# A change to a kernel

A Trainium2 kernel in raw Bass. Each change is traced through the code before it is run; then its result is given, and at the end why.

## The inputs

From the reference program:

~~~python
kernel_name = 'mk_conv_preact_d4_conv_nchw2048_r4_1588b6'
~~~

The reference program's inputs, by name, type and shape:

~~~text
x: float32 [4, 512, 16, 32]
L0_conv_gate_w: float32 [8, 512]
L0_conv_w1: float32 [8, 1024, 512]
L0_conv_w2: float32 [8, 512, 1024]
L0_conv_w3: float32 [8, 1024, 512]
L1_conv_w3: float32 [512, 1, 3]
L1_conv_w7: float32 [512, 1, 7]
L1_conv_w15: float32 [512, 1, 15]
L1_conv_w_mix: float32 [32, 96]
L2_conv_w3: float32 [512, 1, 3]
L2_conv_w7: float32 [512, 1, 7]
L2_conv_w15: float32 [512, 1, 15]
L2_conv_w_mix: float32 [32, 96]
L3_conv_w3: float32 [512, 1, 3]
L3_conv_w7: float32 [512, 1, 7]
L3_conv_w15: float32 [512, 1, 15]
L3_conv_w_mix: float32 [32, 96]
~~~

## The kernel

This version passes the check below. Parts that the changes do not touch are left out, as marked.

~~~python
import concourse.bass as bass
from concourse import mybir
from contextlib import ExitStack
from dataclasses import dataclass
P = 128
BATCH, SEQ, D, F, E = 4, 512, 512, 1024, 8
QUARTERS = SEQ // P
TILES = BATCH * QUARTERS
TOKENS = BATCH * SEQ
TOP_K = 2
KD = D // P
KF = F // P
# ... lines 13 to 19 left out
GATE_AT, GATE_WIDTH = 24, 56
# ... lines 21 to 24 left out
FREE = 1
LAYERS, HEADS, HD = 3, 16, 32
SCALES = (3, 7, 15)
GROUPS = D // HD
COLS = SEQ
SPAN = GROUP_LANES
SPANS = COLS // SPAN
GROUP_SIZE = GROUP * D
PAIR = 2
LEAD = 4
SCALE_AT = (0, (SCALES[0] + 8) * HD, (SCALES[0] + SCALES[1] + 16) * HD)
# ... lines 36 to 41 stand in the diff
    return (SCALES[s] + 1) // QUARTERS + 1
def head_units(h):
    return [divmod(3 * h + m, GROUPS) for m in range(3)]
def head_shared(h):
# ... lines 46 to 62 left out
def head_windows(h):
    return sum(n for _, _, n in head_parts(h)) + 2
HEAD_ORDER = (11, 12, 6, 13, 14, 15, 10, 7, 8, 9, 0, 1, 2, 3, 4, 5)
# ... lines 66 to 70 left out
TASKS = [(l, h, pair) for l in range(LAYERS) for h, pair in LAYER_ORDER]
PIECES = [(j, pair) for pair in range(2) for j in range(1, 7)] + [(j, None) for j in (11, 12, 7, 8, 9, 10, 13, 14, 15, 0)]
HALVES = 6
def same_batches(pair, other):
    return pair is None or other is None or pair == other
PIECE_OF = {(j, pair): max(i for i, (group, part) in enumerate(PIECES) if group == j and same_batches(part, pair))
            for j in range(GROUPS) for pair in (0, 1, None)}
EARLY_AT = {PIECE_OF[11, None]: range(1), PIECE_OF[12, None]: range(1, 3), PIECE_OF[10, None]: range(3, EARLY)}
def last_use(l, i):
    j, pair = PIECES[i]
    return max(n for n, (layer, h, part) in enumerate(TASKS)
               if layer == l and same_batches(part, pair) and any(group == j for _, group in head_units(h)))
RING = 36
RING_PLACE = {11: 0, 12: 14, 6: 28, 13: 0, 14: 14, 15: 0, 10: 14, 7: 28, 8: 0, 9: 16, 0: 8, 1: 24, 2: 0, 3: 14, 4: 19, 5: 28}
HEAD_SEQUENCE = [(l, h) for l in range(LAYERS) for h in HEAD_ORDER]
RING_AFTER, RING_COUNT = [], []
for _i, (_l, _h) in enumerate(HEAD_SEQUENCE):
    _at = RING_PLACE[_h]
    _old = [(_layer, _head) for _layer, _head in HEAD_SEQUENCE[:_i]
            if RING_PLACE[_head] < _at + head_windows(_h) and _at < RING_PLACE[_head] + head_windows(_head)]
    RING_AFTER.append(max((_n + 1 for _n, (_layer, _head, _) in enumerate(TASKS) if (_layer, _head) in _old), default=None))
# ... lines 92 to 95 left out
SINGLE_SLOT = {h: i % SINGLES for i, h in enumerate(HEAD_ORDER)}
SHARES = ((1, 0), (2, 0), (1, 1), (2, 1), (4, None), (5, None), (7, None), (3, None), (6, None), (0, None))
SHARE_OF = {(t, pair): max(i for i, (tile, part) in enumerate(SHARES) if tile == t and same_batches(part, pair))
            for t in range(GROUPS // 2) for pair in (0, 1, None)}
def share_first(i):
    tile, pair = SHARES[i]
    return next(n for n, (h, part) in enumerate(LAYER_ORDER) if head_tile(h) == tile and same_batches(part, pair))
def single_free(n):
    _, h, pair = TASKS[n]
    return max((m + 1 for m, (_, head, part) in enumerate(TASKS[:n])
                if SINGLE_SLOT[head] == SINGLE_SLOT[h] and same_batches(part, pair)), default=None)
def slot_free(l, i):
    tile, pair = SHARES[i]
    first = l * LAYER_TASKS + share_first(i)
    return max((n + 1 for n, (_, h, part) in enumerate(TASKS[:first])
                if TILE_SLOT[head_tile(h)] == TILE_SLOT[tile] and same_batches(part, pair)), default=None)
BANKS = 5
# ... lines 113 to 115 left out
REDUCTIONS = ((8, range(11, 16), None), (12, range(6, 11), None), (15, range(0, 3), None),
              (17, range(3, 5), 0), (18, range(5, 6), 0), (20, range(3, 5), 1), (21, range(5, 6), 1))
PARTS = len(REDUCTIONS)
PART_END = (5, 7)
# ... lines 120 to 125 stand in the diff
         (6, 1): (19,), (6, 2): (20, 21)}
STORES = ((9, 11, 16, range(BATCH)), (13, 6, 11, range(BATCH)), (19, 0, 6, range(PAIR)),
          (19, 0, 3, range(PAIR, BATCH)), (22, 3, 6, range(PAIR, BATCH)))
def build(nc, x, gate_wT, w13T, w2T, taps, mixT, out):
    f32, f32r, i32, u32 = mybir.dt.float32, mybir.dt.float32r, mybir.dt.int32, mybir.dt.uint32
    ALU, ACT, AX = mybir.AluOpType, mybir.ActivationFunctionType, mybir.AxisListType
    acc = nc.dram_tensor("acc", [TOKENS + P, D], f32).ap()
    filters = nc.dram_tensor("filters", [QUARTERS, HD, ROW_OF_FILTERS], f32).ap()
    with ExitStack() as ctx:
        def sb(name, shape, dt=f32):
            return ctx.enter_context(nc.sbuf_tensor(name, shape, dt))
        def sem(name):
            return ctx.enter_context(nc.semaphore(name))
        ident = sb("ident", [P, P])
        group_mean = sb("group_mean", [P, P])
        whole = sb("whole", [P, P])
        y_row = sb("y_row", [P, D])
# ... lines 143 to 146 left out
        lasting = Lasting(ident, group_mean, whole, y_row, to_row, put, row_value, table, sem("filters_out"), sem("up_done"),
                          sem("down_done"), sem("w13_ok"), sem("w2_ok"), sem("added"), sem("sp_passed"), sem("pair_end_ok"))
        block = ctx.enter_context(nc.Block(name="layers"))
        experts_part(nc, block, ctx, x, gate_wT, w13T, w2T, acc, taps, mixT, filters, lasting)
        conv_part(nc, block, ctx, acc, out, filters, lasting)
@dataclass
class Lasting:
    ident: object
# ... lines 155 to 161 left out
    filters_out: object
    up_done: object
    down_done: object
    w13_ok: object
    w2_ok: object
    added: object
    sp_passed: object
# ... lines 169 to 171 left out
def wait_apart(eng, semaphore, value, counter):
    eng.wait_ge(semaphore, value)
    eng.sem_inc(counter, 1)
def experts_part(nc, block, lasting_ctx, x, gate_wT, w13T, w2T, acc, taps, mixT, filters, lasting):
    f32, f32r, i32, u32 = mybir.dt.float32, mybir.dt.float32r, mybir.dt.int32, mybir.dt.uint32
    ALU, ACT, AX = mybir.AluOpType, mybir.ActivationFunctionType, mybir.AxisListType
    ident, group_mean, y_row, to_row, put, row_value, table = (
        lasting.ident, lasting.group_mean, lasting.y_row, lasting.to_row, lasting.put, lasting.row_value, lasting.table)
    filters_out, up_done, down_done, w13_ok, w2_ok, added, sp_passed = (
# ... lines 181 to 185 left out
    with ExitStack() as ctx:
        def sb(name, shape, dt=f32):
            return ctx.enter_context(nc.sbuf_tensor(name, shape, dt))
        def ps(name, shape):
            return ctx.enter_context(nc.psum_tensor(name, shape, f32))
        def sem(name):
            return lasting_ctx.enter_context(nc.semaphore(name))
# ... lines 193 to 227 left out
        filter_sb = late_rows[:, 0:4 * LAGS].rearrange("p (i s n) -> p i s n", i=2, s=2)
        taps_sb = late_rows[:, 4 * LAGS:4 * LAGS + CHUNKS * sum(SCALES)].rearrange("p (c k) -> p c k", c=CHUNKS)
        mix_at = 4 * LAGS + CHUNKS * sum(SCALES)
        mix_sb = late_rows[:, mix_at:mix_at + CHUNKS * 3 * HD].rearrange("p (c s d) -> p c s d", c=CHUNKS, s=3)
# ... lines 232 to 276 left out
        y_ps = ps("y_ps", [P, 512])
# ... lines 278 to 317 left out
        w13_in = [sem(f"w13_in{k}") for k in range(KD)]
# ... lines 319 to 330 left out
        y_ok = sem("y_ok")
# ... lines 332 to 337 left out
        product_ok = sem("product_ok")
        filter_hi_ok = sem("filter_hi_ok")
        filter_ok = sem("filter_ok")
        def first_bank(n):
            return y_ps if n == 2 else hT_ps[:, n * HALF:(n + 1) * HALF, :].rearrange("p k n -> p (k n)")
        def by_group(q):
            return filters[q, :, q * HD:q * HD + CHUNKS * P // HD * 2 * LAGS].rearrange("r (a n) -> r a n", n=2 * LAGS)
        def load_w13(eng, e, k):
            eng.dma_start(w13_raw[:, k], w13T[bass.ds(e, 1), k].rearrange("o p t n -> (o p) t n"))\
               .then_inc(w13_in[k], 16)
        def load_w2(eng, e, half):
            k = slice(half * KF // 2, (half + 1) * KF // 2)
            eng.dma_start(w2_raw[:, k], w2T[bass.ds(e, 1), :, k].rearrange("o p t n -> (o p) t n"))\
               .then_inc(w2_in[half], 16)
        def later_blocks(eng, new_expert, body, after_first):
            eng.wait_ge(table_ready, 1)
            last = last_block_of(eng, table, 0)
            with eng.If(last > FIRST_BLOCKS - 1):
                with eng.Fori(FIRST_BLOCKS, last + 1) as g:
                    body(0, g, False)
            with eng.Fori(1, E) as e:
# ... lines 359 to 363 left out
                with eng.If(last > first):
# ... lines 365 to 367 left out
        def _(sp):
            for b in range(BATCH):
                sp.dma_start(rows[:, b * QUARTERS:(b + 1) * QUARTERS, 0:D], x_rows[b]).then_inc(x_in[b], 16)
            for k in range(KD):
                load_w13(sp, 0, k)
            sp.wait_ge(gate_done, BATCH)
            sp.wait_ge(row_in, 16)
            for half in range(2):
                load_w2(sp, 0, half)
            for b in range(BATCH):
                sp.wait_ge(normed, b + 1)
                sp.dma_start(normal_rows[b], rows[:, b * QUARTERS:(b + 1) * QUARTERS, 0:D]).then_inc(normal_out, 16)
            sp.wait_ge(normal_out, 16 * BATCH)
            sp.dma_start(taps_sb, taps).then_inc(taps_in, 16)
            sp.dma_start(mix_sb, mixT).then_inc(taps_in, 16)
            sp.wait_ge(values_done, 1)
            with sp.Fori(1, E) as e:
                for k in range(KD):
                    sp.wait_ge(w13_ok, (e - 1) * KD + k + 1)
                    if k >= 2:
                        sp.wait_ge(w13_in[k - 2], 16 * (e + 1))
                    load_w13(sp, e, k)
                for half in range(2):
# ... lines 391 to 401 stand in the diff
            def step(ins):
                steps[0] += 1
                ins.then_inc(pool_step, 1)
                pool.wait_ge(pool_step, steps[0])
            step(nc.gpsimd.memset(ident[:, :], 0.0))
            step(nc.gpsimd.affine_select(out=ident[:, :], in_=ident[:, :], compare_op=ALU.not_equal, fill=1.0,
                                         base=0, pattern=[[-1, P]], channel_multiplier=1))
            nc.gpsimd.memset(lasting.whole[:, :], 1.0 / GROUP_SIZE).then_inc(consts, 1)
# ... lines 410 to 438 left out
            def gather(row, source):
                pool.indirect_dma_start(
                    out=block_row[:, :], out_offset=None, in_=source,
                    in_offset=bass.IndirectOffsetOnAxis(row.bitcast(u32), 0)).then_inc(row_in, 16)
            def fetch_rows(g):
                at = slice(g, g + 1) if isinstance(g, int) else bass.ds(g, 1)
                nc.gpsimd.tensor_copy(fetch[:, :], from_row[:, at]).then_inc(fetch_ok, 1)
                wait_apart(pool, fetch_ok, g - (FIRST_BLOCKS - 1), passed)
                gather(fetch[:, 0:1], normal)
            def add_block(g):
                pool.wait_ge(acc_ready, 16)
                wait_apart(pool, added, 16 * (g + 1), y_free)
                nc.gpsimd.tensor_copy(put[:, :], to_row[:, bass.ds(g + 1, 1)]).then_inc(put_ok, 1)
                wait_apart(pool, put_ok, g + 1, passed)
                wait_apart(pool, y_ok, g + 1 + FREE, passed)
# ... lines 454 to 489 left out
        def _(act):
            act.sem_inc(y_ok, FREE)
            act.dma_start(gate_sb[:, :, :], gate_wT).then_inc(gate_in, 16)
            def copy_gate_xT(b):
                for k in range(KD):
                    act.wait_ge(gxT_ps, KD * b + k + 1)
                    nc.scalar.activation(gate_xT[b][:, k, :], gate_banks[k], ACT.Copy).then_inc(gxT_sb, 1)
            act.wait_ge(pool_step, 2)
            nc.scalar.activation(spread[:, 1, 0:1], ident[:, 0:1], ACT.Sqrt)
# ... lines 499 to 501 left out
            nc.scalar.activation(logits_T[:, :], xT_ps[:, :], ACT.Copy).then_inc(logits_T_ok, 1)
            act.wait_ge(rooted, 1)
            nc.scalar.activation(spread[:, 1, :], spread[:, 0, :], ACT.Sqrt).then_inc(rooted, 1)
            def split_w13(e, g0, chunks=range(KD)):
                for k in chunks:
                    act.wait_ge(w13_in[k], 16 * (e + 1))
                    if not isinstance(e, int):
                        act.wait_ge(up_done, g0 * KD + (k + 1 - KD))
                    nc.scalar.activation(w13_hi[:, k], w13_raw[:, k], ACT.Copy).then_inc(w13_hi_ok, 1)
            def split_w2(e, g0):
                if not isinstance(e, int):
                    act.wait_ge(down_done, g0 + FREE)
                for half in range(2):
                    act.wait_ge(w2_in[half], 16 * (e + 1))
                    k = slice(half * KF // 2, (half + 1) * KF // 2)
                    nc.scalar.activation(w2_hi[:, k], w2_raw[:, k], ACT.Copy).then_inc(w2_hi_ok, 1)
# ... lines 518 to 526 stand in the diff
            def hT_high(g):
                act.wait_ge(hT_done, g + 1)
                act.wait_ge(down_done, g + FREE)
                nc.scalar.activation(hT_hi[:, :, :], hT_ps[:, :, :], ACT.Copy).then_inc(hT_hi_ok, 1)
            def weigh_y(g):
                act.wait_ge(down_done, g + 1 + FREE)
                act.wait_ge(y_free, g + 1)
                nc.scalar.activation(y_row[:, :], y_ps[:, :], ACT.Copy,
                                     scale=row_value[:, bass.ds(g + 1, 1)]).then_inc(y_ok, 1)
            def silu_of(g):
                act.wait_ge(up_done, KD * (g + 1))
# ... lines 538 to 540 left out
            def normalise(b):
                act.wait_ge(scales_ok, 1)
                r = rows[:, b * QUARTERS:(b + 1) * QUARTERS, 0:D]
# ... lines 544 to 568 left out
            act.wait_ge(down_done, 1 + FREE)
            act.wait_ge(added, 16)
            nc.scalar.activation(y_row[:, :], y_ps[:, :], ACT.Copy).then_inc(y_taken, 1)
# ... lines 572 to 574 left out
            for i in range(2):
                nc.scalar.activation(filter_sb[:, i, 1].rearrange("p (a d) -> p a d", d=HD),
                                     lasting.whole[:, None, 0:HD].to_broadcast([P, LAGS // HD, HD]), ACT.Copy, scale=0.0).then_inc(filter_zero, 1)
            act.wait_ge(values_ok, 1)
            act.wait_ge(y_taken, 1)
            nc.scalar.activation(y_row[:, :], y_row[:, :], ACT.Copy, scale=row_value[:, 1:2]).then_inc(y_ok, 1)
# ... lines 581 to 587 left out
        def _(dve):
# ... lines 589 to 604 left out
            dve.sem_inc(filters_out, FILTERS_FREE)
            dve.wait_ge(consts, 1)
            nc.vector.tensor_reduce(pick_expert[:, :], ident[:, :].rearrange("p (k e) -> p e k", k=KD), axis=AX.X, op=ALU.add).then_inc(pick_expert_ok, 1)
# ... lines 608 to 620 left out
            nc.vector.tensor_tensor(dev[:, 1, :], dev[:, 0, :], dev[:, 0, :], ALU.mult).then_inc(centred, 1)
# ... lines 622 to 642 left out
            nc.vector.scalar_tensor_tensor(spread[:, 2, :], gmv[:, :, 0], -1.0, lane_stats[:, :, 1], ALU.mult, ALU.mult).then_inc(scales_ok, 1)
# ... lines 644 to 648 left out
            def first_places(n, quarters):
# ... lines 650 to 653 left out
                nc.vector.tensor_tensor(first_place[:, n % 2, t], first_slot_row[:, n, None, :].to_broadcast(wide),
                                        first_slot[:, t, None].to_broadcast(wide), ALU.is_equal).then_inc(first_place_ok, len(quarters))
# ... lines 656 to 661 left out
            def normalise_rows(n):
                dve.wait_ge(row_in, 16 * (n + 1))
                flush()
                nc.vector.tensor_scalar(block_row[:, :], block_row[:, :], row_stats[:, n, 2:3], row_stats[:, n, 3:4],
                                        ALU.subtract, ALU.mult).then_inc(row_normed, 1)
# ... lines 667 to 669 left out
            def xT_low(g):
                dve.wait_ge(xT_hi_ok, g + 1)
                nc.vector.tensor_tensor(xT_lo[:, :, :].rearrange("p a n -> p (a n)"), xT_ps[:, :],
                                        xT_hi[:, :, :].rearrange("p a n -> p (a n)").bitcast(f32), ALU.subtract).then_inc(xT_ok, 1)
            def hT_low(g):
                dve.wait_ge(hT_hi_ok, g + 1)
                nc.vector.tensor_tensor(hT_lo[:, :, :], hT_ps[:, :, :], hT_hi[:, :, :].bitcast(f32),
                                        ALU.subtract).then_inc(hT_ok, 1)
            def hide(g):
# ... lines 679 to 681 left out
                nc.vector.tensor_tensor(hidden[:, :].rearrange("p (a n) -> p a n", a=2),
                                        silu[:, :].rearrange("p (a n) -> p a n", a=2), up_ps[:, :, :],
                                        ALU.mult).then_inc(hidden_ok, 1)
            def split_w2(e, g0):
                for half in range(2):
                    dve.wait_ge(w2_hi_ok, 2 * e + (half + 1))
                    k = slice(half * KF // 2, (half + 1) * KF // 2)
                    nc.vector.tensor_tensor(w2_lo[:, k], w2_raw[:, k], w2_hi[:, k].bitcast(f32),
                                            ALU.subtract).then_inc(w2_ok, 1)
# ... lines 691 to 698 left out
            first_low(0, slice(1, 2)).then_inc(w13_ok, 1)
            xT_low(0)
            first_low(1).then_inc(w13_ok, 1)
            take_first(1)
            first_low(2).then_inc(w13_ok, 1)
            first_low(3).then_inc(w13_ok, 1)
# ... lines 705 to 721 left out
            nc.vector.tensor_tensor(best[:, 2, :].rearrange("p (b q) -> p b q", q=QUARTERS), best[:, 2, :].rearrange("p (b q) -> p b q", q=QUARTERS),
                                    lane_stats[:, :, 1:2].to_broadcast([P, BATCH, QUARTERS]), ALU.mult).then_inc(gap_ready, 1)
# ... lines 724 to 751 left out
            step(nc.vector.tensor_tensor(slot[:, :, :], running[:, :, :].rearrange("p e i -> p i e"),
                                         y_ps[:, 0:P].rearrange("p (i e) -> p i e", e=E), ALU.subtract))
            step(nc.vector.tensor_tensor(both_slots, slot[:, None, :, :].to_broadcast([P, TOP_K, TILES, E]), both_picks, ALU.mult))
# ... lines 755 to 758 left out
            step(nc.vector.tensor_tensor(slot_base[:, :, :], best[:, 6:8, :], slot_low[:, :, :], ALU.subtract))
            nc.vector.tensor_scalar(table[0:1, 0:E], nblocks[0:1, 1, :], 1.0, None, ALU.subtract).then_inc(table_ready, 1)
# ... lines 761 to 763 left out
            def find_block(j):
                step(nc.vector.tensor_tensor(at_block[j], block_row_at[:, None, :].to_broadcast(wide),
                                             slot_base[:, j, :, None].to_broadcast(wide), ALU.is_equal))
                count(nc.vector.tensor_tensor(found_block[:, j, :, 0, :], at_block[j], ids[:, :, None].to_broadcast(wide), ALU.mult))
            def find_place(j):
                count(nc.vector.tensor_tensor(place[:, j], slot_row[:, None, :].to_broadcast([P, TILES, P]),
                                              slot_low[:, j, :, None].to_broadcast([P, TILES, P]), ALU.is_equal))
            def expand_weights(j):
                for v in range(PARTS_OF_WEIGHT):
                    last = nc.vector.tensor_tensor(found_block[:, j, :, 1 + v, :], at_block[j],
                                                   weight_part[:, v, j, :, None].bitcast(f32).to_broadcast(wide), ALU.mult)
# ... lines 775 to 782 left out
            def take_targets():
                step(nc.vector.tensor_scalar(no_row[:, :], row_id[:, :], 0.0, None, ALU.is_equal))
                step(nc.vector.tensor_scalar(no_row[:, :], no_row[:, :], pad_id[:, :], None, ALU.mult))
                count(nc.vector.scalar_tensor_tensor(to_row[:, 1:1 + COLUMNS], row_id[:, :], -1.0, no_row[:, :], ALU.add, ALU.add))
            def take_pair_end():
                step(nc.vector.tensor_reduce(pair_end[0:1, :], pair_over[0:1, :, :], axis=AX.X, op=ALU.add))
                step(nc.vector.tensor_scalar(pair_end[0:1, :], pair_end[0:1, :], nblocks[0:1, 2, E - 1:E], None, ALU.add))
                nc.vector.tensor_scalar(table[0:1, E:E + PAIR], pair_end[0:1, :], 1.0, 16.0, ALU.add, ALU.mult).then_inc(pair_end_ok, 1)
# ... lines 791 to 793 left out
                                        xT_ps[:, 2 * COLUMNS:3 * COLUMNS], ALU.add).then_inc(values_ok, 1)
            def split_w13(e, g0, chunks=range(KD)):
                for k in chunks:
                    dve.wait_ge(w13_hi_ok, KD * e + (k + 1))
# ... lines 798 to 820 stand in the diff
                xT_low(g + 1)
            find_block(0)
            find_place(0)
            weigh_picks()
# ... lines 825 to 844 left out
        def _(pe):
            whole = lasting.whole[:, :]
            pe.sem_inc(down_done, FREE)
            pe.wait_ge(pool_step, 2)
            def keep_clock(n):
                for _ in range(n):
                    nc.tensor.matmul(gate_ps[:, 0, 0:256], ident[:, :], rows[:, TILES - 1, 0:256], start=True, stop=True)
            def transpose_batch(b):
                pe.wait_ge(x_in[b], 16)
                for k in range(KD):
                    if b:
                        pe.wait_ge(gxT_sb, KD * (b - 1) + k + 1)
                    for q in range(QUARTERS):
                        last = nc.tensor.transpose(gate_banks[k][:, q * P:(q + 1) * P],
                                                   rows[:, b * QUARTERS + q, k * P:(k + 1) * P], ident[:, :])
                    last.then_inc(gxT_ps, 1)
            def gate_product(b):
                at = GATE_AT - b * E
                for k in range(KD):
                    pe.wait_ge(gxT_sb, KD * b + k + 1)
                    last = nc.tensor.matmul(xT_ps[k * HD:(k + 1) * HD, :], gate_sb[:, k, at:at + HD], gate_xT[b][:, k, :],
# ... lines 866 to 924 left out
            def down(g, w2_count, taken=False):
                if not taken:
                    pe.wait_ge(y_ok, g + FREE)
# ... lines 928 to 935 left out
                last.then_inc(down_done, 1)
# ... lines 937 to 947 left out
            def first_up_chunk(k):
                pe.wait_ge(w13_hi_ok, k + 1)
                up_group(k, xT_hi, w13_hi)
                pe.wait_ge(w13_ok, k + 1)
# ... lines 952 to 959 left out
            def body(e, g, first):
                pe.wait_ge(xT_ok, g + 1)
                for k in range(KD):
                    pe.wait_ge(w13_ok, KD * e + (k + 1))
# ... lines 964 to 1001 left out
def conv_part(nc, block, lasting_ctx, acc, out, filters, lasting):
    f32, f32r = mybir.dt.float32, mybir.dt.float32r
    ALU, ACT, AX = mybir.AluOpType, mybir.ActivationFunctionType, mybir.AxisListType
    ident, group_mean, whole, filters_out, table = lasting.ident, lasting.group_mean, lasting.whole, lasting.filters_out, lasting.table
    acc_rows = acc[0:TOKENS, :].rearrange("(b p q) n -> b p q n", p=P, q=QUARTERS)
    out_rows = out.rearrange("b (p q) h w -> b p q (h w)", q=QUARTERS)
    phase_rows = filters.rearrange("q r n -> (q r) n")
    begin = (QUARTERS - 1) * HD
    filter_rows = phase_rows[:, begin:begin + CHUNKS * P // HD * 2 * LAGS].rearrange("p (j n) -> p j n", n=LAGS)
    with ExitStack() as ctx:
        def sb(name, shape, dt=f32):
            return ctx.enter_context(nc.sbuf_tensor(name, shape, dt))
        def ps(name, shape):
            return ctx.enter_context(nc.psum_tensor(name, shape, f32))
# ... lines 1016 to 1024 stand in the diff
        squares = rowed[:, 0:PAIR].rearrange("p b q n -> p (b q) n")[:, 0:SQUARES]
        partial = [sb(f"partial{i}", [P, 2, SPANS]) for i in range(2)]
        mean = sb("mean_c", [P, SPANS])
        msq = sb("msq_c", [P, SPANS])
# ... lines 1029 to 1035 left out
        lane_dev2 = sb("lane_dev2", [P, PAIR])
        lane_var = sb("lane_var", [P, PAIR])
        lane_std = sb("lane_std", [P, PAIR])
        lane_rstd = sb("lane_rstd", [P, BATCH])
# ... lines 1040 to 1046 stand in the diff
        single_ok = sem("single_ok")
        lane_step = sem("lane_step")
        lane_stat = sem("lane_stat")
        lane_root = sem("lane_root")
        spread = sem("spread")
        first_ok = sem("first_ok")
# ... lines 1053 to 1068 left out
        def columns(pair):
            return slice(0, COLS) if pair is None else slice(pair * COLS // 2, (pair + 1) * COLS // 2)
        def spans(pair):
            return slice(0, SPANS) if pair is None else slice(pair * SPANS // 2, (pair + 1) * SPANS // 2)
        def batches(pair):
            return range(BATCH) if pair is None else range(PAIR * pair, PAIR * (pair + 1))
        def over_spans(t, pair):
            n = SPANS if pair is None else SPANS // 2
            return t[:, spans(pair), None].to_broadcast([P, n, SPAN])
        def by_span(t):
            return t.rearrange("p (g f) -> p g f", f=SPAN)
        def split_of(j, part, pair):
            if pair is None:
                return split[:, j, part, :, LEAD:LEAD + P, :].rearrange("p a n c -> p a c n")
            return split[:, j, part, pair, LEAD:LEAD + P, :].rearrange("p n c -> p c n")
        def by_batch(t, pair):
            if pair is None:
                return t.rearrange("p (a c n) -> p a c n", a=PAIR, n=P)
            return t.rearrange("p (c n) -> p c n", n=P)
        def by_token(t, pair):
            if pair is None:
                return t.rearrange("p (a n c) -> p a c n", a=PAIR, n=P)
            return t.rearrange("p (n c) -> p c n", n=P)
        def moving(t, pair, back):
            if pair is None:
                return t[:, :, LEAD - back:LEAD - back + P, :].rearrange("p a n c -> p a (n c)")
            return t[:, pair, LEAD - back:LEAD - back + P, :].rearrange("p n c -> p (n c)")
# ... lines 1096 to 1102 stand in the diff
                    sp.wait_ge(head_done, RING_AFTER[i])
                for s, j0, n, taken, count in head_runs(h):
                    at, width = (RING_PLACE[h] + taken) * 2 * P, count * P
                    sp.dma_start(ring[:, at:at + 2 * n * width].bitcast(f32).rearrange("p (a n) -> p a n", n=width),
                                 filter_rows[:, 2 * (l * GROUPS + j0):2 * (l * GROUPS + j0 + n), SCALE_AT[s]:SCALE_AT[s] + width]).then_inc(ring_in[h], 16)
                at = (RING_PLACE[h] + head_windows(h) - 2) * 2 * P
                for half, m in zip((1, 0), head_shared(h)):
                    s, j, count = head_parts(h)[m]
                    begin = SCALE_AT[s] + count * P
                    sp.dma_start(ring[half * P // 2:(half + 1) * P // 2, at:at + 2 * P].bitcast(f32).rearrange("p (a n) -> p a n", n=P),
                                 filter_rows[P // 2:P, 2 * (l * GROUPS + j):2 * (l * GROUPS + j + 1), begin:begin + P]).then_inc(ring_in[h], 16)
                at += 2 * P
                s, j, count = head_parts(h)[head_single(h)]
                begin = SCALE_AT[s] + count * P
                sp.dma_start(ring[:, at + P:at + 2 * P].bitcast(f32), filter_rows[:, 2 * (l * GROUPS + j) + 1, begin:begin + P]).then_inc(ring_in[h], 16)
# ... lines 1118 to 1139 stand in the diff
                sp.wait_ge(placed, tasks)
                for b in bs:
                    sp.dma_start(out_rows[b, :, :, first * HD:end * HD], rowed[:, b, :, first * HD:end * HD]).then_inc(stored, 16)
                    stores += 1
            sp.wait_ge(stored, 16 * stores)
        @block.gpsimd
        def _(pool):
            def both_parts(t, pair):
                if pair is None:
                    return t[:, :, :, LEAD:LEAD + P, :].rearrange("p v a n c -> p v a (n c)")
                return t[:, :, pair, LEAD:LEAD + P, :].rearrange("p v n c -> p v (n c)")
            def share(l, i):
# ... lines 1152 to 1156 left out
                if slot_free(l, i) is not None:
                    pool.wait_ge(head_done, slot_free(l, i))
                for half, j in ((1, 2 * tile), (0, 2 * tile + 1)):
                    nc.gpsimd.tensor_copy(both_parts(shared[half * P // 2:(half + 1) * P // 2, slot], pair),
                                          both_parts(split[P // 2:P, j], pair).bitcast(f32)).then_inc(shared_ok, 1)
            def tail(n):
                l, h, pair = TASKS[n]
                at = SINGLE_SLOT[h]
# ... lines 1165 to 1167 left out
                if single_free(n) is not None:
                    pool.wait_ge(head_done, single_free(n))
                nc.gpsimd.tensor_copy(moving(single[P // 2:P, at], pair, 0),
                                      moving(split[P // 2:P, j, 0], pair, 0).bitcast(f32)).then_inc(single_ok, 1)
                pool.wait_ge(low_ok, piece)
                nc.gpsimd.tensor_copy(moving(single[0:P // 2, at], pair, 0),
                                      moving(split[P // 2:P, j, 1], pair, 0).bitcast(f32)).then_inc(single_ok, 1)
            for l in range(LAYERS):
# ... lines 1176 to 1184 left out
        def _(act):
# ... lines 1186 to 1188 left out
            def take_stream(i):
                j, pair = PIECES[i]
                act.wait_ge(turned, i + 1)
                nc.scalar.activation(stream[:, j, columns(pair)], turn_ps[i % 2][:, columns(pair)], ACT.Copy).then_inc(streamed, 1)
            def high(l, i):
# ... lines 1194 to 1198 left out
                nc.scalar.activation(split_of(j, 0, pair), by_batch(scaled[n % SCALED][:, columns(pair)], pair), ACT.Copy).then_inc(high_ok, 1)
            def square(n):
# ... lines 1201 to 1204 left out
                nc.scalar.activation(squares[:, SQUARE_AT[h], columns(pair)], stream[:, h, columns(pair)], ACT.Square).then_inc(squared, 1)
# ... lines 1206 to 1208 left out
            def place(n):
                l, h, pair = TASKS[n]
                k = n - (LAYERS - 1) * LAYER_TASKS
                act.wait_ge(unturned, k + 1)
                for b in batches(pair):
                    last = nc.scalar.activation(rowed[:, b, :, h * HD:(h + 1) * HD],
                                                turn_ps[k % 2][:, b * P:(b + 1) * P].rearrange("p (q d) -> p q d", d=HD),
# ... lines 1216 to 1219 left out
            for i in range(HALVES):
                if i + 1 < HALVES and i != 2:
# ... lines 1222 to 1226 left out
            take_stream(HALVES)
            for i in range(HALVES, len(PIECES)):
# ... lines 1229 to 1231 left out
            for l in range(1, LAYERS):
# ... lines 1233 to 1245 left out
                for i in range(5, len(PIECES)):
                    high(l, i)
            for n in range((LAYERS - 1) * LAYER_TASKS, LAYERS * LAYER_TASKS):
                place(n)
# ... lines 1250 to 1257 stand in the diff
            def lane_centre(b):
                n = b % PAIR
                dve.wait_ge(lane_stat, LANE_MEANS[b])
                nc.vector.tensor_copy(lane_group[:, b, :], stat_ps[:, 0, 0, 2 * n:2 * n + 2]).then_inc(lane_step, 1)
                dve.wait_ge(lane_step, LANE_BEGUN[b] + 1)
# ... lines 1263 to 1272 stand in the diff
                nc.vector.scalar_tensor_tensor(lane_var[:, :], stat_ps[:, 1, 0, 0:PAIR], EPS, lane_group[:, PAIR * pair:PAIR * (pair + 1), 1],
                                               ALU.add, ALU.add).then_inc(lane_step, 1)
                dve.wait_ge(lane_root, pair + 1)
                nc.vector.reciprocal(lane_rstd[:, PAIR * pair:PAIR * (pair + 1)], lane_std[:, :]).then_inc(lane_step, 1)
# ... lines 1277 to 1280 left out
            def norm_first(i):
# ... lines 1282 to 1286 left out
                nc.vector.tensor_tensor(by_span(scaled[i % SCALED][:, columns(pair)]), by_span(stream[:, j, columns(pair)]),
                                        over_spans(rstd, pair), ALU.mult).then_inc(normed, 1)
            def norm(l, i):
                j, pair = PIECES[i]
                n = l * len(PIECES) + i
                x = by_span(stream[:, j, columns(pair)])
# ... lines 1293 to 1295 left out
                nc.vector.tensor_tensor(t, x, over_spans(mean, pair), ALU.subtract).then_inc(centred, 1)
                dve.wait_ge(centred, n - len(PIECES) + 1)
                nc.vector.tensor_tensor(t, t, over_spans(rstd, pair), ALU.mult).then_inc(normed, 1)
            def low(l, i):
# ... lines 1300 to 1304 left out
                nc.vector.tensor_tensor(split_of(j, 1, pair), by_batch(scaled[n % SCALED][:, columns(pair)], pair),
                                        split_of(j, 0, pair).bitcast(f32), ALU.subtract).then_inc(low_ok, 1)
            def add(n):
# ... lines 1308 to 1311 left out
                x = by_batch(stream[:, h, columns(pair)], pair)
                nc.vector.tensor_tensor(x, x, by_token(head_ps[n % BANKS][:, columns(pair)], pair), ALU.add).then_inc(summed, 1)
            def reduce(r, last_task, heads, pair):
# ... lines 1315 to 1318 left out
                nc.vector.tensor_reduce(into[:, 0, spans(pair)],
                                        stream[:, heads.start:heads.stop, columns(pair)].rearrange("p n (g f) -> p g n f", f=SPAN),
# ... lines 1321 to 1326 left out
            def stats_begin(l, pair):
                at = STAT_FIRST + STAT_STEPS * (2 * (l - 1) + pair)
# ... lines 1329 to 1331 left out
                dve.wait_ge(stat_step, at + 1)
                nc.vector.tensor_tensor(msq[:, g], mean[:, g], mean[:, g], ALU.mult).then_inc(stat_step, 1)
                dve.wait_ge(stat_step, at + 2)
                nc.vector.tensor_tensor(var[:, g], stat_ps[:, 0, 1, g], msq[:, g], ALU.subtract).then_inc(stat_step, 1)
                dve.wait_ge(stat_step, at + 3)
                nc.vector.tensor_scalar(var[:, g], var[:, g], 0.0, EPS, ALU.max, ALU.add).then_inc(stat_step, 1)
            def stats_end(l, pair):
                at = STAT_FIRST + STAT_STEPS * (2 * (l - 1) + pair)
                dve.wait_ge(rooted, 2 * (l - 1) + pair + 1)
                g = spans(pair)
                nc.vector.reciprocal(rstd[:, g], std[:, g]).then_inc(stat_step, 1)
                dve.wait_ge(stat_step, at + STAT_STEPS)
# ... lines 1344 to 1353 stand in the diff
            for i in range(HALVES):
                if i + 1 < HALVES and i != 2:
# ... lines 1356 to 1366 stand in the diff
            for i in range(HALVES, len(PIECES)):
# ... lines 1368 to 1373 stand in the diff
            for l in range(1, LAYERS):
                base = (l - 1) * LAYER_TASKS
                part = PARTS * (l - 1)
                for k in range(EARLY, TAIL):
                    add(base + k)
                    for r, (end, heads, pair) in enumerate(REDUCTIONS):
# ... lines 1380 to 1415 left out
            base = (LAYERS - 1) * LAYER_TASKS
# ... lines 1417 to 1419 left out
        def _(pe):
# ... lines 1421 to 1427 left out
            def spread_lanes(pair):
                pe.wait_ge(lane_step, LANE_STEPS * (pair + 1))
                for b in batches(pair):
                    at = slice(b * P // SPAN, (b + 1) * P // SPAN)
                    ins = nc.tensor.matmul(stat_ps[:, 0, 1, at], lane_rstd[:, b:b + 1].to_broadcast([P, P]), ident[:, 0:P:SPAN], start=True, stop=True)
                ins.then_inc(spread, 1)
            def turn(i):
# ... lines 1435 to 1441 stand in the diff
            def unturn(n):
                l, h, pair = TASKS[n]
                k = n - (LAYERS - 1) * LAYER_TASKS
                pe.wait_ge(summed, n + 1)
                if k >= 2:
                    pe.wait_ge(placed, k - 1)
                for b in batches(pair):
                    last = nc.tensor.transpose(turn_ps[k % 2][:, b * P:(b + 1) * P], stream[:, h, b * P:(b + 1) * P], ident[:, :])
# ... lines 1450 to 1460 left out
            def head(n):
                l, h, pair = TASKS[n]
                i = HEAD_SEQUENCE.index((l, h))
# ... lines 1464 to 1466 left out
                if n >= BANKS:
                    pe.wait_ge(summed, n - BANKS + 1)
                place = head_ps[n % BANKS][:, columns(pair)]
                if pair is None:
                    place = place.rearrange("p (a n) -> p a n", a=PAIR)
                at = RING_PLACE[h]
                for u, (s, j, count) in enumerate(head_parts(h)):
# ... lines 1474 to 1476 left out
                    for a in range(count):
                        kernel_hi, kernel_lo = (ring[:, (2 * at + part * count + a) * P:(2 * at + part * count + a + 1) * P]
# ... lines 1479 to 1487 left out
                    at += count
                between(n, 3)
                a = head_parts(h)[head_shared(h)[0]][2]
                kernel_hi, kernel_lo = (ring[:, (2 * at + part) * P:(2 * at + part + 1) * P] for part in range(2))
# ... lines 1492 to 1496 left out
                at += 1
                a = head_parts(h)[head_single(h)][2]
                kernel_hi, kernel_lo = (ring[:, (2 * at + part) * P:(2 * at + part + 1) * P] for part in range(2))
# ... lines 1500 to 1504 left out
            def between(n, u):
                l, k = divmod(n, LAYER_TASKS)
                if l == 0 and k == 0 and u < 3:
                    turn(2 + u)
                    if u == 2:
                        turn(HALVES - 1)
# ... lines 1511 to 1518 left out
                if l < LAYERS - 1:
# ... lines 1520 to 1524 left out
                if l == LAYERS - 1:
                    if u == 1 and k >= 12:
                        unturn(n - 2)
                    elif 7 <= k < 12 and u < 3:
                        unturn(n - k + 2 * (k - 7) + u - 1)
            def first_turns(pair):
                turn(HALVES * pair)
# ... lines 1532 to 1540 stand in the diff
                    head(l * LAYER_TASKS + k)
                    if l == 0 and k == 2:
                        first_turns(1)
            for m in (2, 1):
                unturn(LAYERS * LAYER_TASKS - m)
_OUT = (BATCH, SEQ, 16, 32)
def kernel(**inputs):
# ... lines 1548 to 1552 left out
    w13T = np.stack([w.transpose(0, 2, 1).reshape(E, KD, P, F) for w in (w1, w3)], axis=3)
    w2T = w2.transpose(0, 2, 1).reshape(E, KF, P, D).transpose(0, 2, 1, 3)
    gate_wT = np.zeros((P, KD, GATE_WIDTH), np.float32)
    gate_wT[:, :, GATE_AT:GATE_AT + E] = a["L0_conv_gate_w"].T.reshape(KD, P, E).transpose(1, 0, 2)
    taps = np.zeros((P, CHUNKS, sum(SCALES)), np.float32)
    mixT = np.zeros((P, CHUNKS, len(SCALES), HD), np.float32)
    for l in range(LAYERS):
        mix = a[f"L{l + 1}_conv_w_mix"]
        for j in range(GROUPS):
            c, lanes = l * CHUNKS_PER_LAYER + j // 4, slice(j % 4, P, P // HD)
            for s, k in enumerate(SCALES):
                m = (GROUPS * s + j) % 3
                begin = sum(SCALES[:s])
                taps[lanes, c, begin:begin + k] = a[f"L{l + 1}_conv_w{k}"][j * HD:(j + 1) * HD, 0, ::-1]
                mixT[lanes, c, s, :] = mix[:, m * HD:(m + 1) * HD].T
# ... lines 1568 to 1574 left out
~~~

## The check

Each version is built for the chip and then run in the instruction-level simulator with its race detector on. The run must end, and the outputs must be finite and agree with the reference within bounds. A version can fail by a data race, a semaphore race, a deadlock, NaN or inf, wrong values, a read of memory that it has not written, or a refusal by the build. The simulator fills memory that was never written with NaN and refuses most reads of bytes that still belong to an earlier tile.

## Change 1, to the kernel above

~~~diff
--- before.py
+++ after.py
@@ -36,6 +36,8 @@
 LAGS = (sum(SCALES) + 8 * len(SCALES)) * HD
 CHUNKS_PER_LAYER = GROUPS * HD // P
 CHUNKS = 2 * (E - 1)
+FILLED = LAYERS * CHUNKS_PER_LAYER
+FILTER_EXPERTS = FILLED // 2
 FILTERS_FREE = 128
 ROW_OF_FILTERS = CHUNKS * P // HD * 2 * LAGS + (QUARTERS - 1) * HD
 def windows(s):
@@ -120,6 +122,8 @@
 SQUARE_AFTER = {h: parts for hs, parts in (((6, 11, 12, 13, 14, 15), 0), ((7, 8, 9, 10), 1), ((0, 1, 2, 3, 4), 2), ((5,), 3))
                 for h in hs}
 LANE_SUMMED, LANE_BEGUN, LANE_MEANS = (5, 13, 23, 28), (5, 13, 28, 31), (1, 2, 5, 5)
+EARLY_GROUPS, LATE_GROUPS = slice(0, 7), slice(7, GROUPS)
+FIRST_OF_PAIR, FIRST_OF_ALL = (2, 5), 7
 LANE_CENTRED, LANE_VARIANCE, LANE_STEPS = 16, 17, 18
 STAT_FIRST, STAT_VARIANCE, STAT_STEPS = 2, 4, 5
 TURNS = {(3, 1): (9,), (3, 2): (10, 11), (4, 1): (12, 13), (4, 2): (14, 15), (5, 1): (16,), (5, 2): (17, 18),
@@ -391,11 +395,12 @@
                     sp.wait_ge(w2_ok, (e - 1) * 2 + half + 1)
                     sp.wait_ge(w13_in[KD - 2 + half], 16 * (e + 1))
                     load_w2(sp, e, half)
-                for i in range(2):
-                    wait_apart(sp, filter_ok, e * 2 + (i - 1), sp_passed)
-                    for q in range(QUARTERS):
-                        sp.dma_start(by_group(q)[:, bass.ds(e * 8 + (4 * i - 8), P // HD)],
-                                     filter_sb[:, i].rearrange("p s n -> p (s n)")).then_inc(filters_out, 16)
+                with sp.If(e < FILTER_EXPERTS + 1):
+                    for i in range(2):
+                        wait_apart(sp, filter_ok, e * 2 + (i - 1), sp_passed)
+                        for q in range(QUARTERS):
+                            sp.dma_start(by_group(q)[:, bass.ds(e * 8 + (4 * i - 8), P // HD)],
+                                         filter_sb[:, i].rearrange("p s n -> p (s n)")).then_inc(filters_out, 16)
         @block.gpsimd
         def _(pool):
             steps = [0]
@@ -518,9 +523,10 @@
             def after_first(e, g0):
                 split_w2(e, g0)
                 if not isinstance(e, int):
-                    for i in range(2):
-                        act.wait_ge(product_ok, e * 2 + (i - 1))
-                        nc.scalar.activation(filter_sb[:, i, 0].bitcast(f32r), filter_sb[:, i, 1], ACT.Copy).then_inc(filter_hi_ok, 1)
+                    with act.If(e < FILTER_EXPERTS + 1):
+                        for i in range(2):
+                            act.wait_ge(product_ok, e * 2 + (i - 1))
+                            nc.scalar.activation(filter_sb[:, i, 0].bitcast(f32r), filter_sb[:, i, 1], ACT.Copy).then_inc(filter_hi_ok, 1)
             def xT_high(g):
                 act.wait_ge(xT_done, g + 1)
                 nc.scalar.activation(xT_hi[:, :, :].rearrange("p a n -> p (a n)"), xT_ps[:, :], ACT.Copy).then_inc(xT_hi_ok, 1)
@@ -798,23 +804,25 @@
                     nc.vector.tensor_tensor(w13_lo[:, k], w13_raw[:, k], w13_hi[:, k].bitcast(f32),
                                             ALU.subtract).then_inc(w13_ok, 1)
             def after_first(e, g0):
-                dve.wait_ge(filters_out, e * 128 + (FILTERS_FREE - 128))
-                for i in range(2):
-                    c = bass.ds(e * 2 + (i - 2), 1)
-                    tap = 0
-                    for s, k in enumerate(SCALES):
-                        at = SCALE_AT[s] + (QUARTERS - 1) * HD
-                        last = nc.vector.tensor_tensor(
-                            filter_sb[:, i, 1, at:at + k * HD].rearrange("p (k d) -> p k d", d=HD),
-                            taps_sb[:, c, tap:tap + k].rearrange("p o k -> p (o k)")[:, :, None].to_broadcast([P, k, HD]),
-                            mix_sb[:, c, s, :].to_broadcast([P, k, HD]), ALU.mult)
-                        tap += k
-                    last.then_inc(product_ok, 1)
+                with dve.If(e < FILTER_EXPERTS + 1):
+                    dve.wait_ge(filters_out, e * 128 + (FILTERS_FREE - 128))
+                    for i in range(2):
+                        c = bass.ds(e * 2 + (i - 2), 1)
+                        tap = 0
+                        for s, k in enumerate(SCALES):
+                            at = SCALE_AT[s] + (QUARTERS - 1) * HD
+                            last = nc.vector.tensor_tensor(
+                                filter_sb[:, i, 1, at:at + k * HD].rearrange("p (k d) -> p k d", d=HD),
+                                taps_sb[:, c, tap:tap + k].rearrange("p o k -> p (o k)")[:, :, None].to_broadcast([P, k, HD]),
+                                mix_sb[:, c, s, :].to_broadcast([P, k, HD]), ALU.mult)
+                            tap += k
+                        last.then_inc(product_ok, 1)
                 split_w2(e, g0)
-                for i in range(2):
-                    dve.wait_ge(filter_hi_ok, e * 2 + (i - 1))
-                    nc.vector.tensor_tensor(filter_sb[:, i, 1].bitcast(f32r), filter_sb[:, i, 1], filter_sb[:, i, 0],
-                                            ALU.subtract).then_inc(filter_ok, 1)
+                with dve.If(e < FILTER_EXPERTS + 1):
+                    for i in range(2):
+                        dve.wait_ge(filter_hi_ok, e * 2 + (i - 1))
+                        nc.vector.tensor_tensor(filter_sb[:, i, 1].bitcast(f32r), filter_sb[:, i, 1], filter_sb[:, i, 0],
+                                                ALU.subtract).then_inc(filter_ok, 1)
             def body(e, g, first):
                 hT_low(g - 1)
                 hide(g)
@@ -1016,9 +1024,9 @@
         def sem(name):
             return lasting_ctx.enter_context(nc.semaphore(name))
         split = sb("split", [P, GROUPS, 2, PAIR, LEAD + P, PAIR], f32r)
+        ring = sb("ring", [P, RING * 2 * P], f32r)
+        rowed = sb("rowed", [P, BATCH, QUARTERS, D])
         stream = sb("stream", [P, GROUPS, COLS])
-        rowed = sb("rowed", [P, BATCH, QUARTERS, D])
-        ring = sb("ring", [P, RING * 2 * P], f32r)
         shared = sb("shared", [P, SLOTS, 2, PAIR, LEAD + P, PAIR], f32r)
         single = sb("single", [P, SINGLES, PAIR, LEAD + P, PAIR], f32r)
         scaled = [sb(f"scaled{i}", [P, COLS]) for i in range(SCALED)]
@@ -1040,7 +1048,7 @@
         stat_ps = ps("stat_ps", [P, 2, 2, SPANS])
         turn_ps = [ps(f"turn_ps{i}", [P, COLS]) for i in range(2)]
         head_ps = [ps(f"head_ps{i}", [P, COLS]) for i in range(BANKS)]
-        rows_in = [sem(f"rows_in{b}") for b in range(BATCH)]
+        rows_in = [[sem(f"rows_in{b}_{half}") for half in range(2)] for b in range(BATCH)]
         split_zeroed = sem("split_zeroed")
         ring_in = [sem(f"ring_in{h}") for h in range(HEADS)]
         shared_ok = sem("shared_ok")
@@ -1096,7 +1104,9 @@
         @block.sync
         def _(sp):
             def load_rows(b):
-                sp.dma_start(rowed[:, b], acc_rows[b]).then_inc(rows_in[b], 16)
+                for half in range(2):
+                    q = slice(half * QUARTERS // 2, (half + 1) * QUARTERS // 2)
+                    sp.dma_start(rowed[:, b, q], acc_rows[b][:, q]).then_inc(rows_in[b][half], 16)
             def load_filters(i):
                 l, h = HEAD_SEQUENCE[i]
                 if RING_AFTER[i] is not None:
@@ -1118,22 +1128,20 @@
                 for half in range(2):
                     sp.dma_start(ring[half * P // 2:(half + 1) * P // 2, at:at + P].bitcast(f32),
                                  filter_rows[P // 2:P, 2 * (l * GROUPS + j), begin:begin + P]).then_inc(ring_in[h], 16)
-            sp.wait_ge(filters_out, FILTERS_FREE + 16 * QUARTERS * CHUNKS)
+            sp.wait_ge(filters_out, FILTERS_FREE + 16 * QUARTERS * FILLED)
+            sp.wait_ge(lasting.w13_ok, KD * E)
+            for i in range(3):
+                load_filters(i)
             sp.wait_ge(lasting.w2_ok, 2 * E)
-            load_filters(0)
-            sp.wait_ge(lasting.w13_ok, KD * E)
             sp.wait_ge(lasting.pair_end_ok, 1)
             for b in range(PAIR):
                 wait_apart(sp, lasting.added, sp.value_load(table[0:1, E + b:E + b + 1], min_val=16, max_val=16 * (MAX_BLOCKS + 1)), lasting.sp_passed)
                 load_rows(b)
             last = last_block_of(sp, table, E - 1)
-            wait_apart(sp, lasting.down_done, last + 1 + FREE, lasting.sp_passed)
-            sp.wait_ge(rows_in[PAIR - 1], 16)
-            load_filters(1)
             wait_apart(sp, lasting.added, 16 * (last + 2), lasting.sp_passed)
             load_rows(2)
             load_rows(3)
-            for i in range(2, len(HEAD_SEQUENCE)):
+            for i in range(3, len(HEAD_SEQUENCE)):
                 load_filters(i)
             stores = 0
             for tasks, first, end, bs in STORES:
@@ -1250,8 +1258,9 @@
         @block.vector
         def _(dve):
             def lane_sums(b):
-                dve.wait_ge(rows_in[b], 16)
                 for q in range(QUARTERS):
+                    if q % 2 == 0:
+                        dve.wait_ge(rows_in[b][q // 2], 16)
                     nc.vector.bn_stats(bn[:, b % PAIR, q, :], rowed[:, b, q, :]).then_inc(lane_step, 1)
                 dve.wait_ge(lane_step, LANE_SUMMED[b] - 1)
                 nc.vector.bn_aggr(lane[:, b % PAIR, :], bn[:, b % PAIR, :, :].rearrange("p q s -> p (q s)")).then_inc(lane_step, 1)
@@ -1263,10 +1272,9 @@
                 nc.vector.tensor_tensor(lane_dev[:, n:n + 1], lane[:, n, 0:1], lane_group[:, b, 0:1], ALU.subtract).then_inc(lane_step, 1)
                 dve.wait_ge(lane_step, LANE_BEGUN[b] + 2)
                 nc.vector.tensor_tensor(lane_dev2[:, n:n + 1], lane_dev[:, n:n + 1], lane_dev[:, n:n + 1], ALU.mult).then_inc(lane_step, 1)
-                if b == 0:
-                    dve.wait_ge(filters_out, FILTERS_FREE + 16 * QUARTERS * CHUNKS)
-                nc.vector.tensor_scalar(stream[:, :, b * P:(b + 1) * P].rearrange("p j (q d) -> p j q d", d=HD),
-                                        rowed[:, b].rearrange("p q (j d) -> p j q d", d=HD),
+            def centre(b, groups):
+                nc.vector.tensor_scalar(stream[:, groups, b * P:(b + 1) * P].rearrange("p j (q d) -> p j q d", d=HD),
+                                        rowed[:, b, :, groups.start * HD:groups.stop * HD].rearrange("p q (j d) -> p j q d", d=HD),
                                         lane_group[:, b, 0:1], None, ALU.subtract).then_inc(first_ok, 1)
             def lane_scale(pair):
                 dve.wait_ge(lane_stat, (PAIR + 1) * (pair + 1))
@@ -1344,10 +1352,12 @@
             lane_sums(0)
             nc.vector.memset(split[:, :, :, :, 0:LEAD, :].rearrange("p j v a n c -> p (j v a) (n c)").bitcast(f32), 0.0).then_inc(split_zeroed, 1)
             lane_centre(0)
+            centre(0, slice(0, GROUPS))
             nc.vector.memset(shared[:, :, :, :, 0:LEAD, :].rearrange("p j v a n c -> p (j v a) (n c)").bitcast(f32), 0.0).then_inc(split_zeroed, 1)
             nc.vector.memset(single[:, :, :, 0:LEAD, :].rearrange("p j a n c -> p (j a) (n c)").bitcast(f32), 0.0).then_inc(split_zeroed, 1)
             lane_sums(1)
             lane_centre(1)
+            centre(1, EARLY_GROUPS)
             lane_scale(0)
             take_spread(0)
             norm_first(0)
@@ -1356,11 +1366,14 @@
                     norm_first(i + 1)
                 low(0, i)
                 if i == 2:
+                    centre(1, LATE_GROUPS)
                     norm_first(i + 1)
                     lane_sums(PAIR)
             lane_sums(PAIR + 1)
             lane_centre(PAIR)
             lane_centre(PAIR + 1)
+            centre(PAIR, EARLY_GROUPS)
+            centre(PAIR + 1, EARLY_GROUPS)
             lane_scale(1)
             take_spread(1)
             norm_first(HALVES)
@@ -1368,6 +1381,9 @@
                 if i + 1 < len(PIECES):
                     norm_first(i + 1)
                 low(0, i)
+                if i == HALVES + 2:
+                    centre(PAIR, LATE_GROUPS)
+                    centre(PAIR + 1, LATE_GROUPS)
                 if i in EARLY_AT:
                     for k in EARLY_AT[i]:
                         add(k)
@@ -1435,7 +1451,7 @@
                 j, pair = PIECES[i]
                 if i >= 2:
                     pe.wait_ge(streamed, i - 1)
-                pe.wait_ge(first_ok, BATCH if pair is None else PAIR * (pair + 1))
+                pe.wait_ge(first_ok, FIRST_OF_ALL if pair is None else FIRST_OF_PAIR[pair])
                 for b in batches(pair):
                     last = nc.tensor.transpose(turn_ps[i % 2][:, b * P:(b + 1) * P], stream[:, j, b * P:(b + 1) * P], ident[:, :])
                 last.then_inc(turned, 1)
@@ -1532,9 +1548,15 @@
                 spread_lanes(pair)
                 for i in range(1, 3):
                     turn(HALVES * pair + i)
+            def keep_clock(n):
+                for _ in range(n):
+                    nc.tensor.matmul(head_ps[BANKS - 1][:, 0:COLS // 2], ident[:, :], rowed[:, 0, 0, 0:COLS // 2], start=True, stop=True)
             lane_means(0)
+            keep_clock(12)
             lane_means(1)
+            keep_clock(1)
             lane_deviations(0)
+            keep_clock(1)
             first_turns(0)
             for l in range(LAYERS):
                 for k in range(LAYER_TASKS):
~~~

### Trace

**1. The diff, hunk by hunk.**
- New constants: `FILLED` = 3·4 = 12, `FILTER_EXPERTS` = 6, `EARLY_GROUPS` 0..6, `LATE_GROUPS` 7..15, `FIRST_OF_PAIR` (2, 5), `FIRST_OF_ALL` 7.
- SP, ACT and DVE wrap the filter work in `If(e < 7)`. Semaphores: `filters_out`, `product_ok`, `filter_hi_ok`, `filter_ok`.
- The SBUF order becomes split, ring, rowed, stream.
- `rows_in` has two semaphores per batch, and `load_rows` issues two DMAs.
- SP issues `load_filters(0..2)` earlier. The `down_done`, `rows_in` and late `w13_ok` waits move or go.
- DVE: `lane_sums` waits per half. `centre` is split out of `lane_centre` and into group ranges.
- PE: `turn` waits on new counts. `keep_clock` writes `head_ps[4]`.

**2. Filter counts.** Experts e = 1..6 pass the `If`.
- Chunks are e·2+i−2: first 0 and 1, middle (e=3) 4 and 5, last (e=6) 10 and 11.
- SP waits `filter_ok` ≥ 2e+i−1, which is 1, 2, ..., 12. DVE makes 12 increments, and ACT's `product_ok` and DVE's `filter_hi_ok` waits also reach 12.
- `filters_out` starts at 128 and gains 128 per expert, so after six it is 896. SP waits 128+16·4·12 = 896. DVE's wait at e=6 is 768, reached after expert 5.
- At e=7 all three engines skip, so no one-sided wait remains in the printed lines.

**3. Are unwritten filter columns read?** The groups written are 0..47. Readers use l·16+j ≤ 47. The furthest read is for scale 15: 832 + 5·128 = 1472, plus the greatest phase shift 96, giving 1568 = `LAGS`. Group 48 is never reached, so the two dropped chunks have no reader.

**4. Are the first three filter loads free of `RING_AFTER`?** If one waited on `head_done`, SP would never load the rows. The units of heads 11 and 12 are all at scale 15, and their places are 0 and 14. Head 6 starts at 28 of 36. Three scale-15 parts of four windows plus two make 14, and three scale-7 parts of two plus two make 8. The helper's lines are partly left out, but places 0..14, 14..28 and 28..36 fit these counts and are disjoint. No wait arises.

**5. Addresses after the reorder.** Relative to the start of `split`:
- split is 16·2·2·132·2·4 = 67584 B, ring 36864, rowed 32768, stream 32768.
- New: ring 67584–104448, rowed 104448–137216, stream 137216–169984.
- Old: stream 67584–100352, rowed 100352–133120, ring 133120–169984.
- The end is unchanged, so `shared` and everything after it stay in place and space does not grow.

**6. Does the early ring DMA land on live expert data?** The expert allocations are left out. The old waits hint at them: the old stream needed `filters_out` (late_rows), the old rowed needed `w13_ok`, and the old ring's first head (14336 B, ending at 147456) needed `w2_ok`. Sizes roughly fit too: two 32768 B splits of w13, rows 32768, w13_raw 32768 and w2_raw 16384 add to 147456, small tensors among them aside. Under that layout the new ring covers rows and the head of w13_raw. Its guards are `filters_out` ≥ 896 and `w13_ok` ≥ 32, which follow the last readers of both. The new rowed covers w13_raw and w2_raw, guarded further by `w2_ok` ≥ 16. This is inferred, but every new wait matches it.

**7. Stream now lies where `down` may read w2_hi and w2_lo.** The removed `wait_apart(sp, lasting.down_done, ...)` had guarded that range. Is `centre(0)` ordered after the last `down`? `lane_centre` has `dve.wait_ge(lane_stat, LANE_MEANS[b])`, and lane_means(0) is PE work after the expert part. The Trainium skill's TensorE page says matmuls complete in program order, so `lane_stat` ≥ 1 means the last `down` has finished. The dropped DVE wait on `filters_out` is covered as well, since SP passes it before issuing any row load.

**8. Row halves.** q slices are 0:2 and 2:4. `lane_sums` waits [b][0] at q=0 and [b][1] at q=2. Each semaphore gets a single increment of 16, and each half is waited on before its first `bn_stats`. Later `centre` reads follow on the same DVE after both waits. Rows 2 and 3 wait `added` ≥ 16·(last+2), which includes the last block's `down`.

**9. `first_ok` order.** Increments are: 1 = batch 0 all, 2 = batch 1 early, 3 = batch 1 late (i=2), 4 and 5 = batches 2 and 3 early, 6 and 7 = their late groups (i=8).
- Pair pieces use groups 1..6, inside early; counts 2 and 5 are right.
- Whole pieces, from index 12 on, need 7, which covers late groups and group 0.
- Late centring touches groups 7..15, disjoint from the pair pieces being turned.

**10. Can turn(12) and DVE block each other?** DVE reaches centre late after `norm_first(9)` and `low(8)`. That needs turn(9), issued at `(3, 1)`, while turn(12) is at `(4, 1)`. DVE needs nothing from turn 12 before i=11, so there is no cycle in the printed order.

**11. Operands of late centring.** `lane_group[:, b, 0:1]` is indexed by b and not rewritten for another batch. DVE already waited on the step that wrote it. Squares reuse rowed batches 0 and 1; `square`'s waits are partly left out, but EARLY adds come only from piece 12 on, after all late centring in DVE order.

**12. `keep_clock`.** It multiplies f32 `ident` by 256 columns of `rowed[:, 0, 0]` into SBUF-to-PSUM output of 1 KiB, a legal form. rowed's data is ordered through `lane_step`, which follows `rows_in[0]`. The results are discarded; the later `head(4)` writes the bank on the same engine.

Which expert tensor held that bank? stat, turn×2 and head×5 make `head_ps[4]` the last one. ACT's final `weigh_y` reads `y_ps`, and the printed PE lines place no wait on the last `y_ok` before `keep_clock`. Should `y_ps` be the last expert bank, the PSUM page's collision rule would apply. Of the other expert banks, hT and up were last read by DVE before its conv part, hence ordered through `lane_step`. The order of the `ps(...)` calls and the tail of the expert PE part are left out, so this stays open and cannot be claimed as a fault.

**13. Weighing.** Counts, filter coverage, the `first_ok` sequence and the ring guards agree. The riskiest visible access is stream over the `down` operands, closed by `dve.wait_ge(lane_stat, LANE_MEANS[b])`. The remaining exposure is an unordered PSUM write by `keep_clock` against ACT's last read of `y_ps`, which depends on unseen allocation. A pass is expected, with a data race as the main alternative.

Verdict before the run: it passes the check (chance of passing: 66 in 100).

### Result

The version failed with a data race.

~~~text
PsumBankConflict: PSUM bank conflict (core 0): Activation READ(y_ps) and the earlier PE WRITE(head_ps4) both use PSUM bank 7, partitions 0-31, and nothing orders them: the earlier instruction is PE instruction #3137 and engine Activation is only synchronized with PE instructions through #3135.
Prior Instruction I-4413 :  PE Matmult out=[dt.float32@head_ps4_set:[[512, 128], [1, 256]]] in=[dt.float32@rowed_set:[[8192, 128], [1, 256]], dt.float32@ident_set:[[128, 128], [1, 128]]] start_tensor_calc=True stop_tensor_calc=True tile_size=(128, 128) tile_position=(0, 0) 
Current Instruction I-810 : ACT Activation out=[dt.float32@y_row_set:[[512, 128], [1, 512]]] in=[dt.float32@y_ps_set:[[512, 128], [1, 512]], 0, dt.float32@row_value_set:R[Activation_tmp_808][[43, 128], [1, 1]], 0] func=ActivationFunctionType.Copy  update:S[y_ok]++1
~~~

## Trying a fix

Step 12 left this open: `head_ps[BANKS - 1]` is `head_ps4`, bank 7, shared with `y_ps`. PE #3137 is a `keep_clock` matmul; Activation's `weigh_y` read knows PE only through #3135. The repair needs a bank whose expert readers DVE already orders: likely `turn_ps[0]`.

~~~diff
--- before.py
+++ after.py
@@ -1551,5 +1551,5 @@
             def keep_clock(n):
                 for _ in range(n):
-                    nc.tensor.matmul(head_ps[BANKS - 1][:, 0:COLS // 2], ident[:, :], rowed[:, 0, 0, 0:COLS // 2], start=True, stop=True)
+                    nc.tensor.matmul(turn_ps[0][:, 0:COLS // 2], ident[:, :], rowed[:, 0, 0, 0:COLS // 2], start=True, stop=True)
             lane_means(0)
             keep_clock(12)
~~~

The discarded products leave bank 7. `turn(0)` overwrites `turn_ps[0]` later on PE, and `take_stream` reads it only after `turned`. Expert accesses to its bank likely precede DVE's last `hT_low` and `hide`, hence `lane_step`. No count or space total changes. The risks are a hidden Activation reader of that bank and a later fault masked by this one, such as the early ring load; a pass is likelier. Chance of passing: 83 in 100.

The patched version passed the check.

The run confirms that the printed conflict is gone and that no other stopped the check; the patched version was not run on a chip. The patch cures the fault: the discarded matmuls leave `y_ps`'s bank, with no wait added and no part of the change given up. That DVE orders the expert readers of `turn_ps[0]`'s bank rested on left-out lines. A PE wait on the last `y_ok` before `keep_clock(12)` is another place to mend; it was not run.

## Why change 1 failed

The deciding rule is the Trainium skill's PSUM page: two engines may not use one bank × quadrant at once. Before the change, the first writer of `head_ps[4]` was likely the fifth head, behind `turn`'s `streamed` wait, an ACT increment that follows `weigh_y` in ACT's order.

On a chip the overlap raises `PSUM_COLLISION` and gives wrong reads. A write landing wholly before the read destroys the last block's y.

The trace in hindsight. Step 12 found the exact pair, "the printed PE lines place no wait on the last `y_ok` before `keep_clock`", then set it aside with "this stays open and cannot be claimed as a fault", and step 13 turned that into a pass. The printed code weighs against treating the bank as neutral: one stat, two turn and five head tensors fill eight banks at one each, so any expert bank has a successor. `head_ps` is the last of the three in the printed conv lines. The place of `y_ps` among the expert banks rests on left-out lines; the message gives it as bank 7.

Step 8 said that rows 2 and 3 wait for the final `added`, but did not draw the contrast: rows 0 and 1 wait on `added` only up to the pair's end, a count from `table`. That is why `lane_means(0)` carries no order against the last `weigh_y`. Step 7's order covers the `down` operands only, on PE's own queue. The counts of steps 2 and 9 hold.

To carry over. When matmuls, dummy or not, are added or moved to the start of a phase that reuses PSUM, find the last ScalarE or VectorE access to the bank's earlier tensor and the wait, or chain of waits, that puts the matmul behind it. If that order is missing and only the bank number is unknown, weigh it as a likely race.
